# PSUM bank-reuse waits in the second attention layer's TensorE program, where the first batches' key projections are made ahead of the layer

A Trainium2 kernel in raw Bass, reviewed for correctness before it was run.

## The reference

~~~python
import numpy as np
import jax
import jax.numpy as jnp
def _softmax(x, axis=-1):
    return jax.nn.softmax(x, axis=axis)
def _gelu(x):
    return jax.nn.gelu(x, approximate=True)
def _silu(x):
    return jax.nn.silu(x)
def _sigmoid(x):
    return jax.nn.sigmoid(x)
def _layernorm(x, axis=-1, eps=1e-05):
    m = jnp.mean(x, axis=axis, keepdims=True)
    v = jnp.var(x, axis=axis, keepdims=True)
    return (x - m) / jnp.sqrt(v + eps)
def _scatter_add(tgt, idx, src, axis=0):
    return tgt.at[idx].add(src)
def _segment_sum(src, seg, n):
    return jax.ops.segment_sum(src, seg, n)
kernel_name = 'mk_flamingo_gated_d2_seqx_r4_308216'
def setup_inputs(seed: int=0):
    np.random.seed(seed)
    _w = jnp.asarray
    def _rec_inputs():
        import jax
        import jax.numpy as jnp
        _rk = jax.random.key(seed)
        x = -0.0002928 + 1 * jax.random.normal(jax.random.fold_in(_rk, 1), (16, 100, 256), jnp.float32)
        _lenS = 100 - jax.random.randint(jax.random.fold_in(_rk, 7), (16,), 0, max(1, 100 // 4) + 1, jnp.int32)
        _lenS2 = 361 - jax.random.randint(jax.random.fold_in(_rk, 8), (16,), 0, max(1, 361 // 4) + 1, jnp.int32)
        _ctx_1024P = jax.random.normal(jax.random.fold_in(_rk, 11), (16, 16, 256), jnp.float32)
        _ctx_1024c = jax.random.dirichlet(jax.random.fold_in(_rk, 511), 0.3 * jnp.ones((16,), jnp.float32), (16, 361))
        _ctx_1024t = jnp.einsum('bsk,bkd->bsd', _ctx_1024c, _ctx_1024P)
        _ctx_1024t = _ctx_1024t * jax.lax.rsqrt(jnp.mean(jnp.square(_ctx_1024t)) + 1e-12) * 0.953939
        ctx_1024 = -1.39393e-06 + 0.999914 * (_ctx_1024t + 0.3 * jax.random.normal(jax.random.fold_in(_rk, 611), (16, 361, 256), jnp.float32))
        _g = jax.random.normal(jax.random.fold_in(_rk, 9001), (2, 2), jnp.float32)
        _g = jnp.sign(_g) * jnp.maximum(jnp.abs(_g), 1.0) + (_g == 0) * 1.0
        g_xattn = _g[0]
        g_ffn = _g[1]
        return (x, ctx_1024, g_xattn, g_ffn)
    x, ctx_1024, g_xattn, g_ffn = _rec_inputs()
    def _L0_xattn_setup():
        import jax, jax.numpy as jnp
        import numpy as np
        import math
        D_MODEL = 256
        N_HEADS = 16
        D_HEAD = D_MODEL // N_HEADS
        key = jax.random.key(seed)
        ks = jax.random.split(key, 11)
        N, L, S = (2, 512, 512)
        inp = {'queries': jax.random.normal(ks[0], (N, L, D_MODEL), dtype=jnp.float32), 'keys': jax.random.normal(ks[1], (N, S, D_MODEL), dtype=jnp.float32), 'values': jax.random.normal(ks[2], (N, S, D_MODEL), dtype=jnp.float32), 'Wq': jax.random.normal(ks[3], (D_MODEL, N_HEADS * D_HEAD), dtype=jnp.float32) / math.sqrt(D_MODEL), 'bq': jnp.zeros((N_HEADS * D_HEAD,), dtype=jnp.float32), 'Wk': jax.random.normal(ks[4], (D_MODEL, N_HEADS * D_HEAD), dtype=jnp.float32) / math.sqrt(D_MODEL), 'bk': jnp.zeros((N_HEADS * D_HEAD,), dtype=jnp.float32), 'Wv': jax.random.normal(ks[5], (D_MODEL, N_HEADS * D_HEAD), dtype=jnp.float32) / math.sqrt(D_MODEL), 'bv': jnp.zeros((N_HEADS * D_HEAD,), dtype=jnp.float32), 'Wo': jax.random.normal(ks[6], (N_HEADS * D_HEAD, D_MODEL), dtype=jnp.float32) / math.sqrt(N_HEADS * D_HEAD), 'bo': jnp.zeros((D_MODEL,), dtype=jnp.float32)}
        return inp
    _L0_xattn_all = _L0_xattn_setup()
    _L0_xattn_in = {k: v for k, v in _L0_xattn_all.items() if k in ('Wq', 'bq', 'Wk', 'bk', 'Wv', 'bv', 'Wo', 'bo')}
    del _L0_xattn_all
    def _L0_ffn_setup():
        import jax, jax.numpy as jnp
        import numpy as np
        TOP_K = 2
        key = jax.random.key(seed)
        ks = jax.random.split(key, 6)
        B, T, H, E, F = (2, 512, 256, 8, 1024)
        s = 0.02
        return {'hidden_states': jax.random.normal(ks[0], (B, T, H), dtype=jnp.float32), 'router_w': jax.random.normal(ks[1], (E, H), dtype=jnp.float32) * s, 'w1': jax.random.normal(ks[2], (E, F, H), dtype=jnp.float32) * s, 'b1': jax.random.normal(ks[3], (E, F), dtype=jnp.float32) * s, 'w2': jax.random.normal(ks[4], (E, H, F), dtype=jnp.float32) * s, 'b2': jax.random.normal(ks[5], (E, H), dtype=jnp.float32) * s}
    _L0_ffn_all = _L0_ffn_setup()
    _L0_ffn_in = {k: v for k, v in _L0_ffn_all.items() if k in ('router_w', 'w1', 'b1', 'w2', 'b2')}
    del _L0_ffn_all
    def _L1_xattn_setup():
        import jax, jax.numpy as jnp
        import numpy as np
        D, H = (256, 16)
        DH = D // H
        def _split_heads(z):
            b, t, _ = z.shape
            return z.reshape(b, t, H, DH).transpose(0, 2, 1, 3)
        key = jax.random.key(seed)
        ks = jax.random.split(key, 11)
        b, t, ta = (2, 512, 375)
        s = 1.0 / np.sqrt(D)
        return {'x': jax.random.normal(ks[0], (b, t, D), dtype=jnp.float32), 'xa': jax.random.normal(ks[1], (b, ta, D), dtype=jnp.float32), 'Wqkv': jax.random.normal(ks[2], (D, 3 * D), dtype=jnp.float32) * s, 'bqkv': jax.random.normal(ks[3], (3 * D,), dtype=jnp.float32) * 0.01, 'Wqkv_aux': jax.random.normal(ks[4], (D, 3 * D), dtype=jnp.float32) * s, 'bqkv_aux': jax.random.normal(ks[5], (3 * D,), dtype=jnp.float32) * 0.01, 'Wo': jax.random.normal(ks[6], (D, D), dtype=jnp.float32) * s, 'bo': jax.random.normal(ks[7], (D,), dtype=jnp.float32) * 0.01, 'g': jnp.zeros((H,), dtype=jnp.float32)}
    _L1_xattn_all = _L1_xattn_setup()
    _L1_xattn_in = {k: v for k, v in _L1_xattn_all.items() if k in ('Wqkv', 'bqkv', 'Wqkv_aux', 'bqkv_aux', 'Wo', 'bo', 'g')}
    del _L1_xattn_all
    def _L1_ffn_setup():
        import jax, jax.numpy as jnp
        import numpy as np
        D_MODEL = 256
        D_FF = 1024
        NUM_M = 2
        E_ROUTER = 8 * NUM_M - 1
        D_FF_R = D_FF // NUM_M
        TOP_K = NUM_M * 2 - 1
        B, T = (2, 512)
        def _expert_stack(x, W1, b1, W2, b2):
            h = jax.nn.gelu(jnp.einsum('btd,edf->ebtf', x, W1) + b1[:, None, None, :], approximate=False)
            return jnp.einsum('ebtf,efd->ebtd', h, W2) + b2[:, None, None, :]
        key = jax.random.key(seed)
        ks = jax.random.split(key, 12)
        s = lambda fan_in: 1.0 / np.sqrt(fan_in)
        x = jax.random.normal(ks[0], (B, T, D_MODEL), dtype=jnp.float32)
        sW1 = jax.random.uniform(ks[1], (1, D_MODEL, D_FF), jnp.float32, -s(D_MODEL), s(D_MODEL))
        sb1 = jax.random.uniform(ks[2], (1, D_FF), jnp.float32, -s(D_MODEL), s(D_MODEL))
        sW2 = jax.random.uniform(ks[3], (1, D_FF, D_MODEL), jnp.float32, -s(D_FF), s(D_FF))
        sb2 = jax.random.uniform(ks[4], (1, D_MODEL), jnp.float32, -s(D_FF), s(D_FF))
        rW1 = jax.random.uniform(ks[5], (E_ROUTER, D_MODEL, D_FF_R), jnp.float32, -s(D_MODEL), s(D_MODEL))
        rb1 = jax.random.uniform(ks[6], (E_ROUTER, D_FF_R), jnp.float32, -s(D_MODEL), s(D_MODEL))
        rW2 = jax.random.uniform(ks[7], (E_ROUTER, D_FF_R, D_MODEL), jnp.float32, -s(D_FF_R), s(D_FF_R))
        rb2 = jax.random.uniform(ks[8], (E_ROUTER, D_MODEL), jnp.float32, -s(D_FF_R), s(D_FF_R))
        gW = jax.random.uniform(ks[9], (D_MODEL, E_ROUTER), jnp.float32, -s(D_MODEL), s(D_MODEL))
        gb = jax.random.uniform(ks[10], (E_ROUTER,), jnp.float32, -s(D_MODEL), s(D_MODEL))
        return {'x': x, 'sW1': sW1, 'sb1': sb1, 'sW2': sW2, 'sb2': sb2, 'rW1': rW1, 'rb1': rb1, 'rW2': rW2, 'rb2': rb2, 'gW': gW, 'gb': gb}
    _L1_ffn_all = _L1_ffn_setup()
    _L1_ffn_in = {k: v for k, v in _L1_ffn_all.items() if k in ('sW1', 'sb1', 'sW2', 'sb2', 'rW1', 'rb1', 'rW2', 'rb2', 'gW', 'gb')}
    del _L1_ffn_all
    return {'x': x, 'ctx_1024': ctx_1024, 'g_xattn': g_xattn, 'g_ffn': g_ffn, 'L0_xattn_Wq': _L0_xattn_in['Wq'], 'L0_xattn_bq': _L0_xattn_in['bq'], 'L0_xattn_Wk': _L0_xattn_in['Wk'], 'L0_xattn_bk': _L0_xattn_in['bk'], 'L0_xattn_Wv': _L0_xattn_in['Wv'], 'L0_xattn_bv': _L0_xattn_in['bv'], 'L0_xattn_Wo': _L0_xattn_in['Wo'], 'L0_xattn_bo': _L0_xattn_in['bo'], 'L0_ffn_router_w': _L0_ffn_in['router_w'], 'L0_ffn_w1': _L0_ffn_in['w1'], 'L0_ffn_b1': _L0_ffn_in['b1'], 'L0_ffn_w2': _L0_ffn_in['w2'], 'L0_ffn_b2': _L0_ffn_in['b2'], 'L1_xattn_Wqkv': _L1_xattn_in['Wqkv'], 'L1_xattn_bqkv': _L1_xattn_in['bqkv'], 'L1_xattn_Wqkv_aux': _L1_xattn_in['Wqkv_aux'], 'L1_xattn_bqkv_aux': _L1_xattn_in['bqkv_aux'], 'L1_xattn_Wo': _L1_xattn_in['Wo'], 'L1_xattn_bo': _L1_xattn_in['bo'], 'L1_xattn_g': _L1_xattn_in['g'], 'L1_ffn_sW1': _L1_ffn_in['sW1'], 'L1_ffn_sb1': _L1_ffn_in['sb1'], 'L1_ffn_sW2': _L1_ffn_in['sW2'], 'L1_ffn_sb2': _L1_ffn_in['sb2'], 'L1_ffn_rW1': _L1_ffn_in['rW1'], 'L1_ffn_rb1': _L1_ffn_in['rb1'], 'L1_ffn_rW2': _L1_ffn_in['rW2'], 'L1_ffn_rb2': _L1_ffn_in['rb2'], 'L1_ffn_gW': _L1_ffn_in['gW'], 'L1_ffn_gb': _L1_ffn_in['gb']}
def reference(x, ctx_1024, g_xattn, g_ffn, L0_xattn_Wq, L0_xattn_bq, L0_xattn_Wk, L0_xattn_bk, L0_xattn_Wv, L0_xattn_bv, L0_xattn_Wo, L0_xattn_bo, L0_ffn_router_w, L0_ffn_w1, L0_ffn_b1, L0_ffn_w2, L0_ffn_b2, L1_xattn_Wqkv, L1_xattn_bqkv, L1_xattn_Wqkv_aux, L1_xattn_bqkv_aux, L1_xattn_Wo, L1_xattn_bo, L1_xattn_g, L1_ffn_sW1, L1_ffn_sb1, L1_ffn_sW2, L1_ffn_sb2, L1_ffn_rW1, L1_ffn_rb1, L1_ffn_rW2, L1_ffn_rb2, L1_ffn_gW, L1_ffn_gb):
    import jax
    import jax.numpy as jnp
    def _L0_xattn_ref(queries, keys, values, Wq, bq, Wk, bk, Wv, bv, Wo, bo):
        import jax, jax.numpy as jnp
        import numpy as np
        import math
        D_MODEL = 256
        N_HEADS = 16
        D_HEAD = D_MODEL // N_HEADS
        N, L, _ = queries.shape
        S = keys.shape[1]
        H, D = (N_HEADS, D_HEAD)
        q = (queries @ Wq + bq).reshape(N, L, H, D)
        k = (keys @ Wk + bk).reshape(N, S, H, D)
        v = (values @ Wv + bv).reshape(N, S, H, D)
        sm = jnp.einsum('nlhd,nshd->nlhs', q, k) / math.sqrt(D)
        sm = jax.nn.softmax(sm, axis=1)
        attn = jnp.einsum('nlhs,nshd->nlhd', sm, v).reshape(N, L, H * D)
        return attn @ Wo + bo
    def _L0_ffn_ref(hidden_states, router_w, w1, b1, w2, b2):
        import jax, jax.numpy as jnp
        import numpy as np
        TOP_K = 2
        x = hidden_states
        router_logits = jnp.einsum('bth,eh->bte', x, router_w)
        topk_values, topk_indices = jax.lax.top_k(router_logits, TOP_K)
        topk_weights = jax.nn.softmax(topk_values.astype(jnp.float32), axis=-1).astype(x.dtype)
        h1 = jnp.einsum('bth,efh->btef', x, w1) + b1
        h1 = jax.nn.gelu(h1, approximate=False)
        expert_outputs = jnp.einsum('btef,ehf->bteh', h1, w2) + b2
        gather_idx = topk_indices[..., None]
        topk_expert_outputs = jnp.take_along_axis(expert_outputs, gather_idx, axis=2)
        mixed_output = jnp.sum(topk_expert_outputs * topk_weights[..., None], axis=2)
        return mixed_output
    def _L1_xattn_ref(x, xa, Wqkv, bqkv, Wqkv_aux, bqkv_aux, Wo, bo, g):
        import jax, jax.numpy as jnp
        import numpy as np
        D, H = (256, 16)
        DH = D // H
        def _split_heads(z):
            b, t, _ = z.shape
            return z.reshape(b, t, H, DH).transpose(0, 2, 1, 3)
        qkv = x @ Wqkv + bqkv
        qkv_a = xa @ Wqkv_aux + bqkv_aux
        q, k, v = (_split_heads(c) for c in jnp.split(qkv, 3, axis=-1))
        qa, ka, va = (_split_heads(c) for c in jnp.split(qkv_a, 3, axis=-1))
        scale = 1.0 / jnp.sqrt(jnp.float32(DH))
        dots = jnp.einsum('bhqd,bhkd->bhqk', q, k) * scale
        dots_aux = jnp.einsum('bhqd,bhkd->bhqk', q, ka) * scale
        p = jax.nn.softmax(dots, axis=-1)
        pa = jax.nn.softmax(dots_aux, axis=-1)
        h_main = jnp.einsum('bhqk,bhkd->bhqd', p, v)
        h_aux = jnp.einsum('bhqk,bhkd->bhqd', pa, va)
        gate = jax.nn.sigmoid(g).reshape(1, H, 1, 1)
        out = h_main * (1.0 - gate) + h_aux * gate
        b, _, t, _ = out.shape
        out = out.transpose(0, 2, 1, 3).reshape(b, t, H * DH)
        return out @ Wo + bo
    def _L1_ffn_ref(x, sW1, sb1, sW2, sb2, rW1, rb1, rW2, rb2, gW, gb):
        import jax, jax.numpy as jnp
        import numpy as np
        D_MODEL = 256
        D_FF = 1024
        NUM_M = 2
        E_ROUTER = 8 * NUM_M - 1
        D_FF_R = D_FF // NUM_M
        TOP_K = NUM_M * 2 - 1
        B, T = (2, 512)
        def _expert_stack(x, W1, b1, W2, b2):
            h = jax.nn.gelu(jnp.einsum('btd,edf->ebtf', x, W1) + b1[:, None, None, :], approximate=False)
            return jnp.einsum('ebtf,efd->ebtd', h, W2) + b2[:, None, None, :]
        shared_enc = _expert_stack(x, sW1, sb1, sW2, sb2).sum(0)
        weights = jax.nn.softmax(x @ gW + gb, axis=-1)
        topv, topi = jax.lax.top_k(weights, TOP_K)
        gated = (jax.nn.one_hot(topi, E_ROUTER, dtype=weights.dtype) * topv[..., None]).sum(axis=-2)
        router_out = _expert_stack(x, rW1, rb1, rW2, rb2)
        router_enc = jnp.einsum('ebtd,bte->btd', router_out, gated)
        return shared_enc + router_enc + x
    x = x + jnp.tanh(g_xattn[0]) * _L0_xattn_ref(_layernorm(x, axis=-1), ctx_1024, ctx_1024, L0_xattn_Wq, L0_xattn_bq, L0_xattn_Wk, L0_xattn_bk, L0_xattn_Wv, L0_xattn_bv, L0_xattn_Wo, L0_xattn_bo)
    x = x + jnp.tanh(g_ffn[0]) * _L0_ffn_ref(_layernorm(x, axis=-1), L0_ffn_router_w, L0_ffn_w1, L0_ffn_b1, L0_ffn_w2, L0_ffn_b2)
    x = x + jnp.tanh(g_xattn[1]) * _L1_xattn_ref(_layernorm(x, axis=-1), ctx_1024, L1_xattn_Wqkv, L1_xattn_bqkv, L1_xattn_Wqkv_aux, L1_xattn_bqkv_aux, L1_xattn_Wo, L1_xattn_bo, L1_xattn_g)
    x = x + jnp.tanh(g_ffn[1]) * _L1_ffn_ref(_layernorm(x, axis=-1), L1_ffn_sW1, L1_ffn_sb1, L1_ffn_sW2, L1_ffn_sb2, L1_ffn_rW1, L1_ffn_rb1, L1_ffn_rW2, L1_ffn_rb2, L1_ffn_gW, L1_ffn_gb)
    return x
_drawn_inputs = setup_inputs
def setup_inputs(seed=0):
    import zlib
    import numpy as np
    out = dict(_drawn_inputs(seed))
    spreads = {'g_ffn': (-1.0, 0.2),
     'L0_xattn_bq': (0.0, 2.0),
     'L0_xattn_bk': (0.0, 0.1),
     'L0_xattn_bv': (0.0, 0.1),
     'L0_xattn_bo': (0.0, 0.1),
     'L1_xattn_g': (0.0, 0.675)}
    factors = {'L0_ffn_b1': 29.111,
     'L0_ffn_b2': 8.0,
     'L1_xattn_bqkv': 27.354,
     'L1_xattn_bqkv_aux': 21.962,
     'L1_xattn_bo': 8.0,
     'L1_ffn_sb1': 6.934,
     'L1_ffn_sb2': 4.892,
     'L1_ffn_rb1': 28.49,
     'L1_ffn_rb2': 8.0,
     'L1_ffn_gb': 8.0}
    for name, (base, spread) in spreads.items():
        noise = np.random.default_rng([zlib.crc32(name.encode()), seed]).standard_normal(out[name].shape)
        drawn = base * np.exp(spread * noise) if base else spread * noise
        out[name] = jnp.asarray(drawn.astype(out[name].dtype))
    for name, factor in factors.items():
        out[name] = (out[name] * factor).astype(out[name].dtype)
    return out
~~~

## The kernel before

This version deadlocked:

~~~text
DeadlockException: Deadlock detected!
simulate(): machine quiescent with 13 timeline(s) still parked — deadlock:
  core 0 I-1405: parked on SemWait { wait: SyncWait { sync_type: semaphore, id: 155, ant_name: Some("at0_den_done"), wait_mode: sem_ge_imm, wait_value: Some(3), wait_reg: None }, receive_overhead_ns: 0 }
  core 0 I-14113: parked on SemWait { wait: SyncWait { sync_type: semaphore, id: 159, ant_name: Some("at0_xT_ready"), wait_mode: sem_ge_imm, wait_value: Some(4), wait_reg: None }, receive_overhead_ns: 12 }
  core 0 I-3862: parked on SemWait { wait: SyncWait { sync_type: semaphore, id: 121, ant_name: Some("ex0_stats_ready"), wait_mode: sem_ge_imm, wait_value: Some(1), wait_reg: None }, receive_overhead_ns: 35 }
  core 0 I-3864: parked on DeviceAcquire { device: Engine { engine: Pool, component: WAIT_STAGE }, role: OTHER, parts: DeviceParts { mask: 65535, mode: 0 } }
  core 0 I-6217: parked on SemWait { wait: SyncWait { sync_type: semaphore, id: 137, ant_name: Some("at0_wo_loaded"), wait_mode: sem_ge_imm, wait_value: Some(11), wait_reg: None }, receive_overhead_ns: 7 }
  core 0 I-6218: parked on DeviceAcquire { device: Engine { engine: DVE, component: WAIT_STAGE }, role: OTHER, parts: DeviceParts { mask: 65535, mode: 0 } }
  core 0 I-6219: parked on DeviceAcquire { device: Engine { engine: DVE, component: WAIT_STAGE }, role: OTHER, parts: DeviceParts { mask: 65535, mode: 0 } }
[cut]
~~~

Parts that the change does not touch are left out, as marked.

~~~python
import math
from contextlib import ExitStack
from dataclasses import dataclass
from typing import Callable
import concourse.bass as bass
from concourse import mybir
F32 = mybir.dt.float32
F16 = mybir.dt.float16
BF16 = mybir.dt.bfloat16
I32 = mybir.dt.int32
U32 = mybir.dt.uint32
ACT = mybir.ActivationFunctionType
ALU = mybir.AluOpType
AX = mybir.AxisListType.X
XY = mybir.AxisListType.XY
P = 128
B, T, D = 16, 100, 256
S = 361
H, DH = 16, 16
KC = D // P
CHUNKS = [(0, 121), (121, 120), (241, 120)]
NJ = len(CHUNKS)
CT = 4
HG = H // CT
PARTS = 4
STACK = PARTS * DH
EPS = 1e-5
# ... lines 28 to 34 left out
PAIRED = B // 2
SPARE = 4 * T
def pair_at(t):
    p = (t - 5) // 2
    return p if t % 2 == 1 and 0 <= p < PAIRED else None
def of_pair(p):
    return slice(2 * p, 2 * p + 2)
# ... lines 42 to 87 left out
EARLY_BYTES = 40960
BYTES = {F32: 4, I32: 4, U32: 4, F16: 2, BF16: 2}
class Pool:
# ... lines 91 to 97 left out
    def fresh(self, name):
        self.owned.append(self.nc.alloc_semaphore(f"{self.stage}_{name}"))
        return self.owned[-1]
    def sem(self, name):
        self.allocated.append(self.spent.pop(0) if self.spent else self.fresh(name))
        return self.allocated[-1]
class Handover:
# ... lines 105 to 141 left out
def attend0(nc, m, consts, psum, xs, prep, early, x_in, ctxT, Wq, bq, Wk, bk, Wv, bv, Wo, bo):
    ident, mhalf, tanhg = consts.ident, consts.mhalf, consts.tanhs[:, 0:1]
    GB, NG = 4, B // 4
    STRIPS, HALVES, PAIRS = 4, 2, 3
    HH = H // HALVES
    HS = H // STRIPS
    NC = 3
# ... lines 149 to 180 left out
    ROOTS = {1: 1, 4: 2, 8: 3}
    ORDER = (("xT", 1), ("key0", 1), ("query", 1), ("value2", 1), ("key1", 1), ("sum", -1), ("value01", 1), ("out", -1))
# ... lines 183 to 396 left out
    def scalar(act):
# ... lines 398 to 401 left out
        def take_k(b, i):
            name = ("key0", "key1")[i]
            act.wait_ge(ready[name], b + 1)
            need(act, scores_ready, NJ * (b - 1))
# ... lines 406 to 456 left out
    def tensor(pe):
        def into(name, b):
            n = ring_at[name, b] - 2
            if n >= 0:
                before, at = ring[n]
                pe.wait_ge(taken[before], at + 1)
            return ring_bank(name, b)
        def transposes(b):
# ... lines 465 to 469 left out
        def project_k(b, i):
            name = ("key0", "key1")[i]
            bank = into(name, b)
            if i == 0:
# ... lines 474 to 485 left out
        def project_v(b, js):
            name = "value2" if js[0] == 2 else "value01"
            bank = into(name, b)
            for j in js:
# ... lines 490 to 494 left out
        def scores(t, j):
# ... lines 496 to 498 left out
            if j == 0:
                pe.wait_ge(taken["key0"], t + 1)
                pe.wait_ge(taken["key1"], t + 1)
                pe.wait_ge(taken["query"], t + 1)
            turns, routes = pair_at(t), pair_at(t - 1)
# ... lines 504 to 595 left out
class Early:
    NC, NK = 4, 3
    def __init__(self, nc, m, consts, psum, ctxT, Wqkv, bqkv, Wqkv_a, bqkv_a, Wo, bo, g):
# ... lines 599 to 608 left out
        self.ctxt = [m.sb(f"ctx{i}", [P, KC, S]) for i in range(self.NC)]
        self.kT = [m.sb(f"kT{i}", [P, KC, T + S]) for i in range(self.NK)]
        self.ctx_loaded = [m.sem(f"ctx_loaded{i}") for i in range(self.NC)]
        self.w_loaded, self.wa_loaded, self.rest_loaded = m.sem("w_loaded"), m.sem("wa_loaded"), m.sem("rest_loaded")
# ... lines 613 to 632 left out
    def tensor(self, pe):
        pe.wait_ge(self.wa_loaded, 32)
        for n in range(KC * self.NK):
            b, i = n // KC, n % KC
            pe.wait_ge(self.ctx_loaded[b], 16)
# ... lines 638 to 641 left out
    def tensor_done(self, pe):
        pe.wait_ge(self.key_taken, KC * self.NK)
    def scalar(self, act):
        act.wait_ge(self.rest_loaded, 16 * 7)
        act.activation(self.gexp[:, :], self.gexp[:, :], ACT.Exp, scale=-1.0).then_inc(self.gexp_ready, 1)
        act.wait_ge(self.wa_loaded, 32)
        for n in range(KC * self.NK):
            b, i = n // KC, n % KC
            act.wait_ge(self.key_ready, n + 1)
# ... lines 651 to 684 left out
def attend1(nc, m, consts, psum, xs, prep, early, fed, first, second):
    ident, mhalf, tanhg = consts.ident, consts.mhalf, consts.tanhs[:, 1:2]
    GB, NG = 4, B // 4
    STRIPS, HALVES, PAIRS = 4, 2, 3
    HH, HS = H // HALVES, H // STRIPS
    NC, NK, NX, PRE = early.NC, early.NK, 3, 2
    KEYS = T + S
    TILES = [(0, T)] + [(T + s0, r) for s0, r in CHUNKS]
    UNITS = len(TILES)
# ... lines 694 to 702 left out
    xT = [m.sb(f"xT{i}", [P, KC, T]) for i in range(NX)]
    qz = [m.sb(f"qz{i}", [P, KC, 2, T]) for i in range(NK)]
    shift = m.sb("shift", [P, HS, T], BF16)
    osb = [[m.sb(f"o{n}{i}", [P, HG * T]) for i in range(2)] for n in "ma"]
# ... lines 707 to 716 left out
    ORDER = (("max", 0), ("key0", 2), ("key1", 2), ("sum_main", -1), ("turn_main", -2), ("xT", 2), ("sum_aux", -1),
# ... lines 718 to 722 left out
    STEPS = range(-2, B + 4)
    ahead = [(n, b) for b in range(PRE) for n in ("value01", "value2")]
    ring = ahead + [(n, t + off) for t in STEPS for n, off in ORDER if on(t + off) and (n, t + off) not in ahead
                    and not (n in ("key0", "key1") and t + off < NK)]
    ring_at = {use: i for i, use in enumerate(ring)}
    score_uses = [use for t in range(-1, B) for u in range(UNITS) for use in (("q", t + 1, u), ("k", t, u)) if on(use[1])]
# ... lines 729 to 816 left out
            dve.wait_ge(by_query_ready, b * UNITS + u + 1)
            if u == 0:
                need(dve, ready["max"], b - 1)
            for half in range(HALVES):
                pair = score_pair("q", b, u, half)
                by_strip = negmax[b % 2][:, :].rearrange("p (s x) -> p s x", s=STRIPS)[:, 2 * half:2 * half + 2, :]
                dve.tensor_reduce(by_strip[:, :, u], pair[0:T, :, 0:T], AX, ALU.max, negate=True)
                dve.tensor_reduce(by_strip[:, :, HS + u], pair[0:T, :, T:KEYS], AX, ALU.max, negate=True).then_inc(max_done, 1)
        def take_max(b):
            dve.wait_ge(ready["max"], b + 1)
            need(dve, by_key_ready, b * UNITS)
            bank = ring_bank("max", b)
            dve.tensor_tensor(shift[:, :, :], bank[:, 0:T].unsqueeze(1).to_broadcast([P, HS, T]),
                              lane[:, :].unsqueeze(2).to_broadcast([P, HS, T]), ALU.mult).then_inc(taken["max"], 1)
        def take_values01(b):
            dve.wait_ge(ready["value01"], b + 1)
            need(dve, ready["sum_aux"], b - 1)
            bank = ring_bank("value01", b)
            for j in (0, 1):
                r = CHUNKS[j][1]
                last = dve.tensor_tensor(va[b % 2][0:r, j, :, 0:DH], heads(bank[0:r, j * D:(j + 1) * D]), heads(bvab[0:r, :]), ALU.add)
            last.then_inc(taken["value01"], 1)
        def take_value2(b):
            dve.wait_ge(ready["value2"], b + 1)
            r = CHUNKS[2][1]
            dve.tensor_tensor(va[b % 2][0:r, 2, :, 0:DH], heads(ring_bank("value2", b)[0:r, 0:D]), heads(bvab[0:r, :]),
                              ALU.add).then_inc(taken["value2"], 1)
        def take_value_own(b):
            dve.wait_ge(ready["value_own"], b + 1)
            need(dve, ready["sum_main"], b - 1)
            dve.tensor_tensor(vm[b % 2][:, :, 0:DH], heads(ring_bank("value_own", b)[0:T, 0:D]), heads(bvb[0:T, :]),
                              ALU.add).then_inc(taken["value_own"], 1)
        def normalize(b, i):
            name = ("turn_main", "turn_aux")[i]
            dve.wait_ge(ready[name], b + 1)
            need(dve, mix_ready, b)
            by_head = ring_bank(name, b)[0:T, :].rearrange("p (h e) -> p h e", e=32)
            dve.reciprocal(rden[:, i, :], by_head[:, :, DH]).then_inc(rden_ready, 1)
            dve.wait_ge(rden_ready, 2 * b + i + 1)
            dve.tensor_tensor(heads(mixed[i][:, :]), by_head[:, :, 0:DH], rden[:, i, :].unsqueeze(2).to_broadcast([T, H, DH]),
                              ALU.mult).then_inc(taken[name], 1)
        def mix_up(b):
            dve.wait_ge(taken["turn_main"], b + 1)
            dve.wait_ge(taken["turn_aux"], b + 1)
            need(dve, ready["mixT"], b)
            dve.tensor_tensor(mix[:, :], mixed[0][:, :], mixed[1][:, :], ALU.add).then_inc(mix_ready, 1)
        def residual(b):
            dve.wait_ge(ready["out"], b + 1)
            dve.wait_ge(x_biased, b + 1)
            dve.scalar_tensor_tensor(out=xs[:, b, :], in0=ring_bank("out", b)[0:T, 0:D], scalar=tanhg[0:T, 0:1],
                                     in1=xs[:, b, :], op0=ALU.mult, op1=ALU.add).then_inc(x_ready, 1)
        first.enter(dve)
        for b in range(PRE):
            take_values01(b)
            take_value2(b)
        fed.vector(dve, 0)
        moments(0)
        newton(0)
        normed(0)
        normed(1)
        fed.vector(dve, 1)
        for t in STEPS:
            if t == -1:
                dve.wait_ge(filled, 10)
            if t == 2:
                second.enter(dve)
            if on(t):
                take_max(t)
            if on(t + 1):
                maxima(t + 1, 0)
            if on(t + 1):
                maxima(t + 1, 1)
            if on(t - 2):
                normalize(t - 2, 0)
            if t == -2:
                moments(1)
            if t > 0 and t % GB == 1 and (t + 3) // GB + 1 < NG:
                moments((t + 3) // GB + 1)
            p = pair_at(t + 1)
            if p is not None:
                dve.wait_ge(x_ready, 2 * p + 2)
                prep.moments(dve, p)
            if on(t + 1):
                maxima(t + 1, 2)
            if on(t - 2):
                normalize(t - 2, 1)
            if on(t + 4) and t + 4 >= 2:
                if (t + 4) % GB == 0:
                    newton((t + 4) // GB)
                normed(t + 4)
            if on(t - 2):
                mix_up(t - 2)
            p = pair_at(t + 1)
            if p is not None:
                prep.normed(dve, p)
            if on(t) and t >= PRE:
                take_values01(t)
            if on(t + 1):
                maxima(t + 1, 3)
            if on(t) and t >= PRE:
                take_value2(t)
            if on(t - 2):
                residual(t - 2)
            if on(t):
                take_value_own(t)
            if t in (-1, 0):
                fed.vector(dve, t + 3)
            if t == 0:
                fed.finished(dve)
                second.leave(dve)
    def scalar(act):
        def take_key(b, i):
            name = ("key0", "key1")[i]
            act.wait_ge(ready[name], b - NK + 1)
            need(act, by_key_ready, (b - NK + 1) * UNITS)
            act.activation(kT[b % NK][:, i, T:KEYS], ring_bank(name, b)[:, 0:S], ACT.Identity, bias=bka[:, i:i + 1]).then_inc(taken[name], 1)
        def take_xT(b):
            act.wait_ge(ready["xT"], b + 1)
            need(act, ready["value_own"], b - NX + 1)
            act.activation(xT[b % NX][:, :, :], ring_bank("xT", b)[:, 0:KC * T].rearrange("p (c t) -> p c t", c=KC),
                           ACT.Copy).then_inc(taken["xT"], 1)
        def take_own(b):
            act.wait_ge(ready["own"], b + 1)
            act.wait_ge(masks_set, 4)
            need(act, by_key_ready, (b - NK + 1) * UNITS)
            bank = ring_bank("own", b)
            for i in range(KC):
                for a in range(2):
                    act.activation(qz[b % NK][:, i, a, :], bank[:, i * T:(i + 1) * T], ACT.Identity, bias=bqm[:, i, a:a + 1], scale=own[:, a:a + 1])
            for i in range(KC):
                last = act.activation(kT[b % NK][:, i, 0:T], bank[:, (KC + i) * T:(KC + i + 1) * T], ACT.Identity, bias=bqk[:, KC + i:KC + i + 1])
            last.then_inc(taken["own"], 1)
        def exponents(b, u):
            r = TILES[u][1]
            act.wait_ge(by_key_ready, b * UNITS + u + 1)
            if u == 0:
                need(act, ready["sum_aux"], b - 1)
            for half in range(HALVES):
                act.activation(probs[b % 2][0:r, u, half * HH:(half + 1) * HH, :].rearrange("p (s h) t -> p s (h t)", s=2),
                               score_pair("k", b, u, half)[0:r, :, 0:HS * T], ACT.Exp).then_inc(exp_done, 1)
                if u == 1 and pair_at(b) is not None:
                    prep.take_turn(act, pair_at(b), half, score_pair("k", b, 1, half))
            if u == 0 and pair_at(b - 1) is not None:
                prep.take_logits(act, pair_at(b - 1), score_pair("k", b, 0, 1)[:, 0, :])
        def take_sum(b, i):
            name = ("sum_main", "sum_aux")[i]
            act.wait_ge(ready[name], b + 1)
            need(act, ready[("turn_main", "turn_aux")[i]], b - 1)
            act.activation(osb[i][b % 2][:, :], ring_bank(name, b)[:, 0:HG * T], ACT.Copy).then_inc(taken[name], 1)
        def take_mixT(b):
            act.wait_ge(ready["mixT"], b + 1)
            need(act, ready["out"], b)
            act.activation(mixT[:, :, :], ring_bank("mixT", b)[:, 0:KC * T].rearrange("p (c t) -> p c t", c=KC), ACT.Copy).then_inc(taken["mixT"], 1)
        first.enter(act)
        act.wait_ge(w_loaded, 32)
        fed.scalar(act, 0)
        fed.scalar(act, 1)
        for t in STEPS:
            if t == 2:
                second.enter(act)
            if on(t + 2) and t + 2 >= NK:
                take_key(t + 2, 0)
            if on(t):
                exponents(t, 0)
            if on(t + 2) and t + 2 >= NK:
                take_key(t + 2, 1)
            if on(t - 1):
                take_sum(t - 1, 0)
            if on(t):
                exponents(t, 1)
            if on(t + 2):
                take_xT(t + 2)
            if on(t - 1):
                take_sum(t - 1, 1)
            if on(t + 2):
                take_own(t + 2)
            if t < 0:
                fed.scalar(act, t + 4)
            if t == -1:
                second.leave(act)
            if on(t):
                exponents(t, 2)
            if t == 3:
                prep.scale_bias(act)
            if on(t - 2):
                take_mixT(t - 2)
            p = pair_at(t + 1)
            if p is not None:
                prep.scale_normed(act, p)
            if on(t):
                exponents(t, 3)
            if t >= B:
                late_scalar(act, prep, psum, t)
            if t == B + 1:
                prep.early_scalar(act)
    def tensor(pe):
        def into(name, b):
            n = ring_at[name, b] - 2
            if n >= 0:
                before, at = ring[n]
                pe.wait_ge(taken[before], at + 1)
            return ring_bank(name, b)
        def scores_free(kind, b, u):
            n = score_at[kind, b, u]
            for before, half in ((n - 2, 1), (n - 1, 0)):
                if before >= 0:
                    k, at, v = score_uses[before]
                    pe.wait_ge(max_done if k == "q" else exp_done, (at * UNITS + v) * HALVES + half + 1)
        def turn_max(b):
            bank = into("max", b)
            pe.wait_ge(max_done, (b + 1) * UNITS * HALVES)
            pe.transpose(bank[:, 0:T], negmax[b % 2][:, :], ident[0:T, 0:T]).then_inc(ready["max"], 1)
        def project_key(b, i):
            name = ("key0", "key1")[i]
            bank = into(name, b)
            if i == 0:
                pe.wait_ge(ctx_loaded[b % NC], 16 * (b // NC + 1))
            for c in range(KC):
                last = pe.matmul(bank[:, 0:S], wa[:, c, i * P:(i + 1) * P], ctxt[b % NC][:, c, :], start=(c == 0), stop=(c == KC - 1))
            last.then_inc(ready[name], 1)
        def turn_x(b):
            bank = into("xT", b)
            pe.wait_ge(xhat_ready, b + 1)
            for c in range(KC):
                last = pe.transpose(bank[:, c * T:(c + 1) * T], xhat[b % 2][:, c * P:(c + 1) * P], ident[0:T, 0:T])
            last.then_inc(ready["xT"], 1)
        def project_own(b):
            bank = into("own", b)
            pe.wait_ge(taken["xT"], b + 1)
            for i in range(2 * KC):
                for c in range(KC):
                    last = pe.matmul(bank[:, i * T:(i + 1) * T], w[:, c, i * P:(i + 1) * P], xT[b % NX][:, c, :], start=(c == 0), stop=(c == KC - 1))
            last.then_inc(ready["own"], 1)
        def by_query(b, u):
            scores_free("q", b, u)
            if u == 0:
                pe.wait_ge(taken["own"], b + 1)
                if b < NK:
                    pe.wait_ge(early.key_taken, KC * (b + 1))
                else:
                    pe.wait_ge(taken["key1"], b - NK + 1)
            if u == 2 and pair_at(b - 1) is not None:
                pe.wait_ge(prep.turn_taken, 2 * pair_at(b - 1) + 1)
            i, a = u // 2, u % 2
            for strip in range(STRIPS):
                rows = slice(32 * strip, 32 * strip + 32)
                last = pe.matmul(score_pair("q", b, u, strip // 2)[0:T, strip % 2, 0:KEYS], qz[b % NK][rows, i, a, :], kT[b % NK][rows, i, :],
                                 start=True, stop=True)
            last.then_inc(by_query_ready, 1)
        def by_key(b, u):
            k0, r = TILES[u]
            scores_free("k", b, u)
            turns, routes = pair_at(b), pair_at(b - 1)
            if u == 0 and routes is not None:
                prep.logits(pe, routes, score_pair("k", b, 0, 1)[:, 0, :])
            if u == 1 and routes is not None:
                pe.wait_ge(prep.logits_taken, routes + 1)
            if u == 1 and turns is not None:
                for half in range(HALVES):
                    prep.turn(pe, turns, half, score_pair("k", b, 1, half))
            if u == 2 and turns is not None:
                pe.wait_ge(prep.turn_taken, 2 * turns + 2)
            for i in range(KC):
                for strip in range(STRIPS):
                    rows = slice(32 * strip, 32 * strip + 32)
                    pe.matmul(score_pair("k", b, u, strip // 2)[0:r, strip % 2, i * 2 * T:(i + 1) * 2 * T], kT[b % NK][rows, i, k0:k0 + r],
                              qz[b % NK][rows, i, :, :], start=(i == 0), stop=False, skip_group_check=True)
            if u == 0:
                pe.wait_ge(taken["max"], b + 1)
            for strip in range(STRIPS):
                rows = slice(32 * strip, 32 * strip + 32)
                last = pe.matmul(score_pair("k", b, u, strip // 2)[0:r, strip % 2, 0:HS * T], sel[rows, min(u, 1), 0:r],
                                 shift[rows, :, :], start=False, stop=True, skip_group_check=True)
            last.then_inc(by_key_ready, 1)
        def sum_up(b, i):
            name = ("sum_main", "sum_aux")[i]
            bank = into(name, b)
            units = ((0,), (1, 2, 3))[i]
            pe.wait_ge(exp_done, (b * UNITS + units[-1] + 1) * HALVES)
            pe.wait_ge(taken["value_own"], b + 1)
            for g_ in range(HG):
                for u in units:
                    r = TILES[u][1]
                    for c in range(CT):
                        h = g_ * CT + c
                        vals = va[b % 2][0:r, u - 1, h, :] if i else vm[b % 2][:, h, :]
                        last = pe.matmul(bank[32 * c:32 * c + 32, g_ * T:(g_ + 1) * T], vals, probs[b % 2][0:r, u, h, :],
                                         start=(u == units[0]), stop=(u == units[-1]))
            last.then_inc(ready[name], 1)
        def turn_sums(b, i):
            name = ("turn_main", "turn_aux")[i]
            bank = into(name, b)
            pe.wait_ge(taken[("sum_main", "sum_aux")[i]], b + 1)
            for g_ in range(HG):
                last = pe.transpose(bank[0:T, g_ * P:(g_ + 1) * P], osb[i][b % 2][:, g_ * T:(g_ + 1) * T], ident[:, :])
            last.then_inc(ready[name], 1)
        def value(bank, at, r, lhs, rhs):
            for c in range(KC):
                last = pe.matmul(bank[0:r, at:at + D], lhs(c), rhs(c), start=(c == 0), stop=(c == KC - 1))
            return last
        def values01(b):
            bank = into("value01", b)
            pe.wait_ge(scaled, 9)
            pe.wait_ge(ctx_loaded[b % NC], 16 * (b // NC + 1))
            for j in (0, 1):
                s0, r = CHUNKS[j]
                last = value(bank, j * D, r, lambda c: ctxt[b % NC][:, c, s0:s0 + r], lambda c: wa[:, c, D:2 * D])
            last.then_inc(ready["value01"], 1)
        def values2(b):
            bank = into("value2", b)
            s0, r = CHUNKS[2]
            value(bank, 0, r, lambda c: ctxt[b % NC][:, c, s0:s0 + r], lambda c: wa[:, c, D:2 * D]).then_inc(ready["value2"], 1)
        def values_own(b):
            bank = into("value_own", b)
            value(bank, 0, T, lambda c: xT[b % NX][:, c, :], lambda c: w[:, c, 2 * D:3 * D]).then_inc(ready["value_own"], 1)
        def turn_mix(b):
            bank = into("mixT", b)
            pe.wait_ge(mix_ready, b + 1)
            for c in range(KC):
                last = pe.transpose(bank[:, c * T:(c + 1) * T], mix[:, c * P:(c + 1) * P], ident[0:T, 0:T])
            last.then_inc(ready["mixT"], 1)
        def project_out(b):
            bank = into("out", b)
            pe.wait_ge(taken["mixT"], b + 1)
            value(bank, 0, T, lambda c: mixT[:, c, :], lambda c: wo[:, c, :]).then_inc(ready["out"], 1)
        fed.drained(pe)
        first.enter(pe)
        second.leave(pe)
        for b in range(PRE):
            values01(b)
            values2(b)
        for t in STEPS:
            if t == 2:
                second.enter(pe)
            if t == -1:
                pe.wait_ge(filled, 10)
                pe.wait_ge(rest_loaded, 16 * 7)
            if on(t):
                turn_max(t)
            if on(t + 1):
                by_query(t + 1, 0)
            if on(t + 2) and t + 2 >= NK:
                project_key(t + 2, 0)
            if on(t):
                by_key(t, 0)
            if on(t + 2) and t + 2 >= NK:
                project_key(t + 2, 1)
            if on(t + 1):
                by_query(t + 1, 1)
            if on(t - 1):
                sum_up(t - 1, 0)
            if on(t - 2):
                turn_sums(t - 2, 0)
            if on(t):
                by_key(t, 1)
            if on(t + 2):
                turn_x(t + 2)
            if on(t - 1):
                sum_up(t - 1, 1)
            if on(t + 1):
                by_query(t + 1, 2)
            if on(t - 2):
                turn_sums(t - 2, 1)
            if t == -2:
                pe.wait_ge(w_loaded, 32)
            if on(t + 2):
                project_own(t + 2)
            if on(t):
                by_key(t, 2)
            if on(t) and t >= PRE:
                values01(t)
            if on(t + 1):
                by_query(t + 1, 3)
            if on(t - 2):
                turn_mix(t - 2)
            if on(t):
                if t >= PRE:
                    values2(t)
                by_key(t, 3)
            if on(t - 2):
                project_out(t - 2)
            if on(t):
                values_own(t)
            if t == B:
                pe.wait_ge(exp_done, B * UNITS * HALVES)
            if t >= B:
                late_tensor(pe, prep, psum, t)
            if t == B + 1:
                prep.early_tensor(pe)
        for name, at in ring[-2:]:
            pe.wait_ge(taken[name], at + 1)
        pe.wait_ge(prep.logits_taken, PAIRED)
    return Programs(sync, gpsimd, vector, scalar, tensor)
class Chain:
    def __init__(self, eng, sem):
        self.eng, self.sem, self.n = eng, sem, 0
    def __call__(self, instruction):
        instruction.then_inc(self.sem, 1)
        self.n += 1
        self.eng.wait_ge(self.sem, self.n)
@dataclass
# ... lines 1218 to 1244 left out
def experts(nc, m, consts, psum, xs, name, x_out, router, router_b, pack1, pack2, b2, top, ff, shared):
    ident, mhalf, tanhg = consts.ident, consts.mhalf, consts.tanhs[:, 3:4] if shared else consts.tanhs[:, 2:3]
    N, GATHERS, SCATTERS = 3, 6, 4
    E = router.shape[1]
    TOK = B * T
    TILES = (TOK * top + E * (P - 1)) // P
    ALL = -(-TOK // P)
    NT = TILES
    FC = ff // P
    UNIT = 4
    U = FC // UNIT
    B1 = KC * ff
    GB, NG = 4, B // 4
    CB = top * B
    PAD_ROW = TOK * top
    BIG = -3.0e38
    xhat = m.sb("xhat", [T, B, D])
    xhd = nc.dram_tensor(f"{name}_normed", (TOK, D), F32).ap()
    ways = nc.dram_tensor(f"{name}_results", (PAD_ROW + TILES * P, D), F32).ap()
# ... lines 1264 to 1269 left out
    rev = m.sb("rev", [P, E])
    before = m.sb("before", [P, E, E])
    tok = m.sb("tok", [T, B])
    pad_row = m.sb("pad_row", [P, TILES])
# ... lines 1274 to 1277 left out
    if shared:
        sw1_in, sb1_in, sw2_in, sb2_in = shared
        FS = sw1_in.shape[1] // P
        GT = GB * T
# ... lines 1282 to 1288 left out
        sw_loaded, sh_ready, sh_taken, sy_ready, sy_taken, sx_ready, base_step, sb2_ready = (
            m.sem(n) for n in ("sw_loaded", "sh_ready", "sh_taken", "sy_ready", "sy_taken", "sx_ready", "base_step", "sb2_ready"))
    else:
        xTr = [m.sb(f"xTr{i}", [P, KC, 2 * T]) for i in range(2)]
        b2all = m.sb("b2", [P, E, D])[:, :, :]
    turned, turn_taken, logits_ready, logits_taken = (m.sem(n) for n in ("turned", "turn_taken", "logits_ready", "logits_taken"))
    norm_steps = [0]
    def turned_in(i):
        return sxT[:, :, i * 2 * T:(i + 1) * 2 * T] if shared else xTr[i % 2][:, :, :]
    def norm_then(dve, instruction):
        instruction.then_inc(newton_step, 1)
        norm_steps[0] += 1
        dve.wait_ge(newton_step, norm_steps[0])
    def load(sp):
# ... lines 1303 to 1305 left out
        if shared:
# ... lines 1307 to 1310 left out
            sp.dma_start(sb2[:, :], sb2_in.partition_broadcast(P)).then_inc(sw_loaded, 16)
        else:
            sp.dma_start(b2all, b2.partition_broadcast(P)).then_inc(b2_loaded, 16)
    def fill(pool):
        iota = pool.iota
        imprecise = dict(allow_small_or_imprecise_dtypes=True)
        pool.memset(ones[:, :], 1.0).then_inc(half_set, 1)
        pool.memset(before[:, :, :], 1.0).then_inc(half_set, 1)
        iota(cols[:, :], pattern=[[1, P]], base=0, channel_multiplier=0, **imprecise).then_inc(consts_set, 1)
        iota(steps_of_p[:, :], pattern=[[P, ALL]], base=0, channel_multiplier=0, **imprecise).then_inc(consts_set, 1)
# ... lines 1321 to 1324 left out
        pool.affine_select(out=tri[:, :], in_=ones[:, 0:T], compare_op=ALU.is_gt, fill=0.0, base=0,
                           pattern=[[1, T]], channel_multiplier=-1).then_inc(consts_set, 1)
        pool.affine_select(out=before[:, :, :], in_=before[:, :, :], compare_op=ALU.is_gt, fill=0.0, base=0,
                           pattern=[[1, E], [-1, E]], channel_multiplier=0).then_inc(consts_set, 1)
    def moments(dve, p):
# ... lines 1330 to 1365 left out
    def logits(pe, p, bank):
        pe.wait_ge(w_loaded, 16 if router_b is None else 32)
        pe.wait_ge(turn_taken, 2 * p + 2)
        for j in range(2):
# ... lines 1370 to 1373 left out
    def take_logits(act, p, bank):
        act.wait_ge(logits_ready, p + 1)
        raw = sel if router_b is None else key
        act.activation(raw[:, of_pair(p), :], bank[0:T, SPARE:SPARE + 2 * E].rearrange("p (b e) -> p b e", e=E), ACT.Copy).then_inc(logits_taken, 1)
    def scale_bias(act):
# ... lines 1379 to 1392 left out
    def main(m, early=None):
        gates = m.sb("gates", [T, top, B])
        weighted_row = [m.sb(f"weighted{i}", [T, D]) for i in range(2)]
        PARTS_N = 2 * NG
        if shared:
# ... lines 1398 to 1400 left out
            addend = m.sb("addend", [T, B, D])
        else:
            parts = [m.sb(f"ways{i}", [T, GB, D])[:, :, :] for i in range(PARTS_N - NG)]
        parts += [xhat[:, g * GB:(g + 1) * GB, :] for g in range(NG)]
# ... lines 1405 to 1482 left out
        def add_last(pool, g):
            for i in range(g * top, (g + 1) * top):
                b = g * GB + GB - 1
                pool.wait_ge(weighted, i + 1)
                need(pool, last_added, i if i % top else 0)
                pool.tensor_tensor(xs[:, b, :], xs[:, b, :], weighted_row[i % 2][:, :], ALU.add).then_inc(last_added, 1)
        def add_ways(dve, g):
            for i in range(g * top, (g + 1) * top):
                way = i % top
                dve.wait_ge(ways_in[i % PARTS_N], 16 * (i // PARTS_N + 1))
                need(dve, added, i * (GB - 1) if way else 0)
                for j in range(GB - 1):
                    b = g * GB + j
# ... lines 1496 to 1562 left out
        def vector(dve):
# ... lines 1564 to 1567 left out
            def route():
# ... lines 1569 to 1615 left out
                then(dve.tensor_reduce(tiles_of[:, :], full[:, :, :], AX, ALU.add))
                then(dve.tensor_tensor(below[:, :, :], before[0:T, :, :], tiles_of[:, :].unsqueeze(1).to_broadcast([T, E, E]), ALU.mult))
                then(dve.tensor_reduce(start[:, :], below[:, :, :], AX, ALU.add))
                then(dve.tensor_tensor(end[:, :], start[:, :], tiles_of[:, :], ALU.add))
# ... lines 1620 to 1678 left out
        def scalar(act):
# ... lines 1680 to 1694 left out
            if router_b is None:
                act.activation(norm_rec[:, :], norm_sum[:, :], ACT.Exp).then_inc(exp_out, 1)
                early.scalar(act)
            else:
                act.activation(sel[:, :, :], key[:, :, :], ACT.Exp).then_inc(exp_out, 1)
            if shared:
# ... lines 1701 to 1792 left out
def build(nc, a, out):
    with ExitStack() as ctx:
        base = nc.sbuf_base
        arena = ctx.enter_context(nc.sbuf_tensor("arena", [P, (nc.sbuf_usable_end - base) // 4 - 16], F32))
        psum = ctx.enter_context(nc.psum_tensor("kept_psum", [P, 8, 512], F32))
# ... lines 1798 to 1832 left out
def kernel(**inputs):
# ... lines 1834 to 1844 left out
    for name in ("L1_xattn_Wqkv", "L1_xattn_bqkv", "L1_xattn_Wqkv_aux", "L1_xattn_bqkv_aux"):
        laid[name] = np.concatenate([by_strip(part) if i < 2 else part
                                     for i, part in enumerate(np.split(laid[name], 3, axis=-1))], axis=-1)
    laid["pack1_in"], laid["pack1_out"] = packed(np, a["L1_ffn_rW1"], a["L1_ffn_rW2"], a["L1_ffn_rb1"])
# ... lines 1849 to 1852 left out
    for name, arr in laid.items():
        arrays[f"in_{name}"] = np.ascontiguousarray(arr)
        handles[name] = nc.dram_tensor(f"in_{name}", arr.shape, mybir.dt.from_np(arr.dtype), kind="ExternalInput").ap()
    out = nc.dram_tensor("out_x", (B, T, D), F32, kind="ExternalOutput").ap()
# ... lines 1857 to 1859 left out
~~~

## The change

The second attention layer passes many short PSUM uses through a ring of two banks, and TensorE may take a bank only once the use two places earlier has been evacuated. The context keys of the first `NK` batches are now projected earlier, by `Early`, so the `key0` and `key1` semaphores count from batch `NK`. The change makes the bank-reuse wait use that shifted count, in line with `take_key` and `by_query`, so that TensorE can go on past the first in-layer key projection.

~~~diff
--- before.py
+++ after.py
@@ -1013,9 +1013,9 @@
         def into(name, b):
             n = ring_at[name, b] - 2
             if n >= 0:
                 before, at = ring[n]
-                pe.wait_ge(taken[before], at + 1)
+                pe.wait_ge(taken[before], at + 1 - (NK if before in ("key0", "key1") else 0))
             return ring_bank(name, b)
         def scores_free(kind, b, u):
             n = score_at[kind, b, u]
             for before, half in ((n - 2, 1), (n - 1, 0)):
~~~

## The check

The check is the build for the chip, then a run in the instruction-level simulator with its race detector on. The run must end, and the outputs must be finite and agree with the reference within bounds. The ways it can end:

A. it passes
B. a data race: two accesses to the same memory (SBUF, PSUM or DRAM) that nothing orders, a PSUM bank conflict among them
C. a semaphore race: a wait that different increments can meet, or an increment or clear that is not ordered with a wait and can change what the wait sees
D. deadlock or hang: instructions wait on each other for ever, whether the build finds the cycle, the simulator stops, or the run times out
E. NaN or inf turns up in an output or on the way
F. wrong values: finite, but they differ from the reference by more than the check allows
G. a read of memory that was never written or still holds another tile's data, or an access out of bounds
H. the build refuses the kernel: no space, an operand or instruction that the hardware rules do not allow, or a check of the builder such as low-precision accumulation
I. the chip stops the program with an error

## The review, before the run

**The old stop.** The earlier report fits one cause.
- VectorE stood at a wait for 11. `maxima(2, 2)` waits for `b * UNITS + u + 1` = 2·4+2+1 = 11, so `by_query(2, 2)` had not run.
- In step t=1 TensorE does `key0(3)`, `by_key(1,0)`, `key1(3)`, `by_query(2,1)`, then `sum_main(0)`. That last use has `key0(3)` two places back in the ring.
- The old wait was 3+1 = 4, which matches the parked wait for 4. `taken["key0"]` could only be 1.

**New count.** `at + 1 - (NK if before in ("key0", "key1") else 0)` gives 1 for batch 3 and 13 for batch 15.
- ScalarE's `take_key(b, i)` runs only for b ≥ 3 and increments once per call, so it reaches 1 to 13.
- The ring drops key uses with `t + off < NK`, so `at` is never below 3 and the wait never falls to 0 or less.
- The wait is exact. It is not weaker than needed, so the bank cannot be overwritten before ScalarE has read it.

**Other users of the key counts.**
- `take_key` waits `ready[name]` ≥ b−NK+1, and TensorE increments it only for b ≥ NK. Equal.
- `by_query` waits `early.key_taken` ≥ KC·(b+1) for b < 3 and `taken["key1"]` ≥ b−NK+1 afterwards. ScalarE takes `key0` before `key1`, so the second covers the first.
- The closing `ring[-2:]` wait concerns `mixT` and `out`, so it needs no shift.

**Ring order against program order.** At t ≥ 1 the visible start of `ORDER` (`max`, `key0`, `key1`, `sum_main`, `turn_main`, `xT`, `sum_aux`) is the order of the TensorE calls. At t=1 `turn_main` is off, so `xT(3)` waits for `key1(3)`. ScalarE takes that after `exponents(1,0)`, whose matmuls were issued earlier.

**Cycles after the old stop.**
- t=1: `take_sum(0,0)` follows `key1(3)`. `by_query(2,2)` then needs `exponents(1,1)` half 0, and `by_key(1,1)` is already issued. `own(3)` waits for `take_xT(3)`, which is ready.
- t=2: `mixT(0)` waits for `mix_up(0)`. That needs `normalize(0,1)` after `maxima(3,2)`, both fed by earlier TensorE work. `value2(2)` waits for `take_values01(2)`, which follows `mix_up(0)`. No loop.
- t=4: `prep.moments` waits `x_ready` ≥ 2. `residual(0)` and `residual(1)` run at t=2 and t=3.
- t ≥ 14: no keys are on, and `sum_main` waits for the previous step's `value_own`.

**Buffers.**
- `kT` and `qz` have three copies. Both writers wait `by_key_ready` ≥ (b−2)·4, the last reader of batch b−3.
- `ctxt` has four copies. The parked wait for 3 is consistent with a reload of batch 6 waiting for `ready["value2"]` = 3. The loader's text is not shown.
- Score pairs: `scores_free` waits for use n−2 half 1 and use n−1 half 0, which is right for three pairs. The `SPARE` columns are covered by the `turn_taken` and `logits_taken` waits in `by_query` and `by_key`.

**PSUM accumulation.** In `by_key` only i=0 has `start=True`; i=1 writes other columns with clear bits and overwrites. The Trainium skill's PSUM page says such a start clears bits over the bank and quadrants but keeps data, so a turned block in `SPARE` survives. `sum_up` closes each head group in a quadrant before the next one starts.

**Numerics.** The change moves no data. The bf16 `shift` enters numerator and denominator alike and cancels.

**Least trust.** The stopped run never got TensorE, VectorE or ScalarE to `second.enter` at t=2, or to the later `prep`, `late_*` and second expert code. `Handover` and much of `prep` are not shown. The visible `second.leave` calls all come before t=2, and the work they follow (`fed.vector`, `fed.scalar`) was already past on VectorE and ScalarE.

Chances: A 0.74, B 0.06, C 0.03, D 0.08, E 0.02, F 0.03, G 0.02, H 0.01, I 0.01.
Forecast: A

## The result

The version passed the check. It also gave the right result on a Trainium2 chip.

## Why

**What decides.** The two versions differ in one line. The earlier one deadlocked; this one ended with right values in the simulator and on the chip. So the old wait value was the stop, and nothing behind it stops the machine.

**The old stop, in code order.**
- TensorE at t=1 issues `project_key(3, 0)`, `by_key(1, 0)`, `project_key(3, 1)`, `by_query(2, 1)`, then `sum_up(0, 0)`, and only later `by_query(2, 2)`.
- `ring` leaves out key uses with `t + off < NK`, so at t=1 it runs `max` 1, `key0` 3, `key1` 3, `sum_main` 0. Two places before `sum_main` 0 stands `key0` 3, and the old wait was 3 + 1 = 4.
- ScalarE at t=1 runs `take_key(3, 0)`, `exponents(1, 0)`, `take_key(3, 1)`, `take_sum(0, 0)`. The fourth `key0` increment is `take_key(6, 0)` at t=4, after `take_sum(0, 0)`.
- `take_sum(0, 0)` needs `ready["sum_main"]`, which TensorE raises at the end of `sum_up(0, 0)`. TensorE and ScalarE wait on each other.
- VectorE reaches `maxima(2, 2)`, which wants 2·4 + 2 + 1 = 11, while `by_query(2, 1)` has raised the count to 10.

The parked values 4 and 11 fit. The `at0_` names do not contradict this, since `Pool.sem` hands out spent semaphores under their old names.

**Why the new count is right.** `at + 1 - NK` is 1 for batch 3 and 13 for batch 15. `take_key` runs once per key half for batches 3 to 15, so each count reaches 13. It is the same origin as `act.wait_ge(ready[name], b - NK + 1)` and `pe.wait_ge(taken["key1"], b - NK + 1)`.

**Small slips (not run).**
- With a shift of `NK - 1` the wait before `sum_main` 0 would be 2. That needs `take_key(4, 0)` at t=2, behind `take_sum(0, 0)`: the same cycle.
- With a shift of `NK + 1` the wait on `key1` 3 before `xT` 3 would be 0. The earlier score waits on TensorE reach `exp_done` 10, which is `exponents(1, 0)`, and `take_key(3, 1)` follows that on ScalarE. No shown wait would then keep `turn_x(3)` from overwriting the bank that ScalarE still reads.
- For `key0` the matter is milder: `by_query(2, 1)` already waits for `exp_done` 9, raised after `take_key(3, 0)` in ScalarE's order.
- Without the test on the name, every other ring wait would ask for a count three too low.

**Other buffers.** `need(act, by_key_ready, (b - NK + 1) * UNITS)` keeps `take_key` and `take_own` off `kT` and `qz` until batch b−3 has been read. The body of `score_pair` is left out; if it gives use n the halves 2n and 2n+1 of three pairs in turn, those reuse halves 2n−3 and 2n−2, exactly the two that `scores_free` waits for. `turn_taken` and `logits_taken` guard the columns from `SPARE` on.

**Not settled.** The bodies of `Handover`, the context loader, `late_tensor` and most of `prep` are left out. The pass covers them as they ran; their ordering cannot be argued from the lines printed. Six of the thirteen parked lines are cut, and the match of parked instructions to code rests on their values.

## On a chip

The version gave the right result on a Trainium2 chip. The check counts a PSUM bank conflict among the races. On a chip, the Trainium skill's page "PSUM — Partial Sum Buffer" says, the hardware neither arbitrates nor stalls two engines on one bank and quadrant: it flags the collision, and the data can be wrong. The number and the conditions of the chip runs are not shown.

## The review in hindsight

The forecast was right. The deciding step was the pairing of the two counts: "`taken["key0"]` could only be 1" against the old wait for 4, then "it reaches 1 to 13" on the ScalarE side. With both ends counted from batch 3, the wait was shown to be neither too strong nor too weak.

The review also went past the old stop and looked for a second cycle at t=1, 2, 4 and 14, which a repair of a deadlock calls for. It put its least trust in code that the stopped run had not reached; the run shows that this code holds.

Two points were left thin. The match to the parked wait for 4 passes over its name, `at0_xT_ready`, which belongs to another stage; `self.spent.pop(0)` in `Pool.sem` explains it. And the review did not say for which use the changed wait alone protects the bank: `key0` 3 is also covered by `by_query(2, 1)`, while `key1` 3 depends on the changed wait.

## What to carry to other kernels

When the first trips of a loop's work move elsewhere and no longer raise its semaphores, every wait on those semaphores that is counted by trip needs the new origin, including waits built generically from a table of names. Count the increments and the waits at the first and the last remaining trip: here 1 and 13 on both sides. A wait left at the old origin can ask for an increment that lies behind the waiter; here the machine stopped at the first such wait. After such a repair, follow each engine past the old stop, because the stopped run proves nothing about later code.
